# A change to a kernel

A Trainium2 kernel in Tile for eight cores. Each change is traced through the code before it is run; then its result is given, and at the end why.

## The inputs

The reference program's inputs, by name, type and shape, before any split over the cores:

~~~text
L0_attn_x: bfloat16 [1, 2048, 256]
L0_attn_w_qkv: bfloat16 [768, 256]
L0_attn_w_out: bfloat16 [256, 256]
L0_ffn_rg_w: bfloat16 [16, 256]
L0_ffn_ru_w: bfloat16 [16, 256]
L0_ffn_extra_scale: bfloat16 [16]
L0_ffn_extra_bias: bfloat16 [16]
L0_ffn_Wg: bfloat16 [16, 176, 256]
L0_ffn_Wu: bfloat16 [16, 176, 256]
L0_ffn_Wd: bfloat16 [16, 256, 176]
L0_ffn_Sg: bfloat16 [352, 256]
L0_ffn_Su: bfloat16 [352, 256]
L0_ffn_Sd: bfloat16 [256, 352]
L0_c: bfloat16 [1, 256]
L0_wmod: bfloat16 [256, 1536]
~~~

## The kernel

This version passes the check below. Lines that stand in the diff are not repeated here, as marked.

~~~python
import numpy as np
import ml_dtypes
from contextlib import ExitStack
from concourse import mybir
import concourse.bass as bass
BF = mybir.dt.bfloat16
F32 = mybir.dt.float32
AF = mybir.ActivationFunctionType
ALU = mybir.AluOpType
AX = mybir.AxisListType
NEG = -1.0e30
def input_shard_spec():
    return {}
def _tables():
    qa = np.arange(64)[:, None]
    ka = np.arange(128)[None, :]
    ok = (ka >= qa) & (ka <= qa + 64)
    std = np.where(ok, 0.0, NEG).astype(np.float32)
    first = np.where(ok & (ka >= 64), 0.0, NEG).astype(np.float32)
    tab = np.zeros((8, 128, 256), np.float32)
    for r in range(8):
        f = first if r == 0 else std
        tab[r, :, 0:128] = np.eye(128)
        tab[r, :, 128:192] = f.T
        tab[r, :, 192:256] = std.T
    p = np.arange(128)
    small = np.zeros((128, 18), np.float32)
    small[:, 0] = (p % 32) < 16
    small[:, 1] = (p % 32) >= 16
    small[:, 2:18] = np.arange(16)[None, :]
    exp16 = (np.arange(128)[None, :] // 8 == np.arange(16)[:, None]).astype(np.float32)
    return tab.astype(ml_dtypes.bfloat16), small, exp16.astype(ml_dtypes.bfloat16)
def kernel(tc, ins, outs):
    nc = tc.nc
    x = ins["L0_attn_x"]
    tab_np, small_np, exp_np = _tables()
    tab = nc.inline_tensor(tab_np, name="c_tab")
    small = nc.inline_tensor(small_np, name="c_small")
    exp16 = nc.inline_tensor(exp_np, name="c_exp16")
    with ExitStack() as es:
        es.enter_context(nc.allow_non_contiguous_dma(reason="weights in reduced layouts"))
        cst = es.enter_context(tc.tile_pool(name="cst", bufs=1))
        wk = es.enter_context(tc.tile_pool(name="wk", bufs=3))
        ps = es.enter_context(tc.tile_pool(name="ps", bufs=4, space=bass.MemoryType.PSUM))
        def bank(dt=F32, tag="b"):
            n = 512 if dt == F32 else 1024
            return ps.tile([128, n], dt, tag=tag, name="b" + tag)
        def ct(shape, dt, name):
            return cst.tile(shape, dt, name=name)
        pid = nc.sync.partition_id()
        xo = ct([128, 2, 256], BF, "xo")
        nc.sync.dma_start(out=xo[:], in_=x[0, bass.ds(pid * 256, 256), :].rearrange("(n p) d -> p n d", p=128))
        xh = ct([64, 256], BF, "xh")
        nc.sync.dma_start(out=xh[:], in_=x[0, bass.ds((pid * 256 + 1984) % 2048, 64), :])
        ctab = ct([128, 256], BF, "ctab")
        nc.sync.dma_start(out=ctab[:], in_=tab[bass.ds(pid, 1), :, :].rearrange("o p f -> (o p) f"))
        wm3 = ins["L0_wmod"][:, :].rearrange("(k p) f -> p k f", p=128)
# ... lines 58 to 71 stand in the diff
        for hh in range(2):
            for q in range(8):
                nc.sync.dma_start(
                    out=wd[hh][q:128:8, :, :], in_=ins["L0_ffn_Wd"][:, 128 * hh : 128 * hh + 128, 22 * q : 22 * q + 22]
                )
# ... lines 77 to 82 stand in the diff
        cc = ct([128, 2], BF, "cc")
        nc.scalar.dma_start(out=cc[:], in_=ins["L0_c"][0, :].rearrange("(k p) -> p k", p=128))
        nc.scalar.dma_start(out=wmod[:, :, 0:512], in_=wm3[:, :, 0:512])
        nc.scalar.preload_act_table_set("natural_log_exp_and_others")
        csm = ct([128, 18], F32, "csm")
        nc.gpsimd.dma_start(out=csm[:], in_=small[:, :])
        cex = ct([16, 128], BF, "cex")
        nc.gpsimd.dma_start(out=cex[:], in_=exp16[:, :])
        bias_sb = ct([128, 16], BF, "bias_sb")
# ... lines 92 to 97 stand in the diff
        warm = ct([128, 512], BF, "warm")
        nc.vector.memset(warm[:], 0.0)
        epsc = ct([128, 1], F32, "epsc")
        nc.vector.memset(epsc[:], 1e-5)
        mv = ct([128, 3, 2], F32, "mv")
        nc.vector.memset(mv[:], 1.0)
        ones = ct([128, 128], F32, "ones")
        nc.vector.memset(ones[:], 1.0)
        va = ct([128, 4, 16, 17], BF, "va")
        nc.gpsimd.memset(va[:], 1.0)
        def warm_up(n, rhs):
            pw = bank()
            for _ in range(n):
                nc.tensor.matmul(pw[:, 0 : rhs.shape[-1]], lhsT=warm[:, 0:128], rhs=rhs, start=True, stop=True)
        warm_up(8, warm[:])
        th = ct([128, 2], F32, "th")
        nc.scalar.activation(out=th[:], in_=cc[:], func=AF.Exp, scale=-1.0)
        s2 = ct([128, 2], F32, "s2")
        nc.vector.tensor_scalar(out=s2[:], in0=th[:], scalar1=1.0, scalar2=None, op0=ALU.add)
        nc.vector.reciprocal(out=s2[:], in_=s2[:])
        sc = ct([128, 2], BF, "sc")
        nc.vector.tensor_tensor(out=sc[:], in0=s2[:], in1=cc[:], op=ALU.mult)
        def mod_cols(js, tag):
            pm = bank(tag=tag)
            for n, j in enumerate(js):
                for k in range(2):
                    for kk in range(2):
                        nc.tensor.matmul(
                            pm[:, 2 * n + k : 2 * n + k + 1],
                            lhsT=wmod[:, kk, 256 * j + 128 * k : 256 * j + 128 * k + 128],
                            rhs=sc[:, kk : kk + 1],
                            start=(kk == 0),
                            stop=(kk == 1),
                        )
            return pm
        pmA = mod_cols((0, 1), "b")
        st = ct([128, 3, 6], F32, "st")
        rs = ct([128, 3], F32, "rs")
        lnv = ct([128, 3], F32, "lnv")
        srcs = [(xo[:, 0, :], 128), (xo[:, 1, :], 128), (xh[:], 64)]
        for n, (s_, np_) in enumerate(srcs):
            nc.vector.bn_stats(out=st[:np_, n, :], in_=s_)
        for n, (s_, np_) in enumerate(srcs):
            nc.vector.bn_aggr(out=mv[:np_, n, :], in_=st[:np_, n, :])
        modA = ct([128, 4], F32, "modA")
        nc.vector.tensor_copy(out=modA[:, 0:2], in_=pmA[:, 0:2])
        nc.vector.tensor_scalar(out=modA[:, 2:4], in0=pmA[:, 2:4], scalar1=1.0, scalar2=None, op0=ALU.add)
        nc.scalar.activation(out=lnv[:], in_=mv[:, :, 1], func=AF.Ln, bias=epsc[:])
        nc.scalar.activation(out=rs[:], in_=lnv[:], func=AF.Exp, scale=-0.5)
        xn = ct([128, 3, 256], BF, "xn")
        nmr = ct([128, 1], F32, "nmr")
        nc.vector.scalar_tensor_tensor(out=nmr[:], in0=mv[:, 1, 0:1], scalar=-1.0, in1=rs[:, 1:2], op0=ALU.mult, op1=ALU.mult)
        nc.scalar.activation(out=xn[:, 1, :], in_=xo[:, 1, :], func=AF.Identity, scale=rs[:, 1:2], bias=nmr[:])
        for n in (0, 2):
            s_, np_ = srcs[n]
# ... lines 153 to 166 stand in the diff
        def score_masks(cp):
            pbs[cp] = [bank(tag="sb"[cp]) for _ in range(4)]
            for g in range(4):
                nc.tensor.matmul(
                    pbs[cp][g][:].rearrange("p (s n q) -> p s n q", s=2, n=4),
                    lhsT=ident,
                    rhs=masks[cp].unsqueeze(2).to_broadcast([128, 2, 4, 64]),
                    start=True,
                    stop=False,
                    skip_group_check=True,
                )
        score_masks(0)
        hT = ct([128, 2, 320], BF, "hT")
        ptrs = [bank(BF) for _ in range(2)]
        for n in (0, 1):
            for k in range(2):
                nc.tensor.transpose(out=ptrs[k][:, 64 + 128 * n : 192 + 128 * n], in_=xn[:, n, 128 * k : 128 * k + 128], identity=ident)
        for k in range(2):
            nc.tensor.transpose(out=ptrs[k][:, 0:64], in_=xn[0:64, 2, 128 * k : 128 * k + 128], identity=ident[0:64, 0:64])
        nc.vector.tensor_scalar(
            out=hT[:, 0, :], in0=ptrs[0][:, 0:320], scalar1=modA[:, 2:3], scalar2=modA[:, 0:1], op0=ALU.mult, op1=ALU.add
        )
        nc.scalar.activation(out=hT[:, 1, :], in_=ptrs[1][:, 0:320], func=AF.Identity, scale=modA[:, 3:4], bias=modA[:, 1:2])
        kT = ct([128, 2, 320], BF, "kT")
        qP = ct([128, 2, 2, 256], BF, "qP")
        pk = [None, None]
        pq = [None, None]
        for m in range(2):
            pk[m] = bank()
            pq[m] = bank()
            for k in range(2):
                nc.tensor.matmul(
                    pk[m][:, 0:320], lhsT=wqkv[:, k, 256 + 128 * m : 384 + 128 * m], rhs=hT[:, k, :], start=(k == 0), stop=(k == 1)
                )
            for k in range(2):
                nc.tensor.matmul(
                    pq[m][:, 0:256], lhsT=wqkv[:, k, 128 * m : 128 * m + 128], rhs=hT[:, k, 64:320], start=(k == 0), stop=(k == 1)
                )
        nc.vector.tensor_copy(out=kT[:, 0, :], in_=pk[0][:, 0:320])
        nc.scalar.activation(out=qP[:, 0, 0, :], in_=pq[0][:, 0:256], func=AF.Copy, scale=even)
        nc.scalar.activation(out=qP[:, 0, 1, :], in_=pq[0][:, 0:256], func=AF.Copy, scale=odd)
        nc.vector.tensor_tensor(
            out=qP[:, 1],
            in0=pq[1][:, 0:256].unsqueeze(1).to_broadcast([128, 2, 256]),
            in1=csm[:, 0:2].unsqueeze(2).to_broadcast([128, 2, 256]),
            op=ALU.mult,
        )
        nc.scalar.copy(out=kT[:, 1, :], in_=pk[1][:, 0:320])
        def filler(n):
            pf = bank()
            for _ in range(n):
                nc.tensor.matmul(pf[:], lhsT=warm[:, 0:128], rhs=warm[:], start=True, stop=True)
        def scores(cp):
            for m in range(2):
                for s in range(2):
                    c = 2 * cp + s
                    for g in range(4):
                        pb5 = pbs[cp][g][:].rearrange("p (s m a q) -> p s m a q", s=2, m=2, a=2)
                        nc.tensor.matmul(
                            pb5[:, s, m],
                            lhsT=kT[32 * g : 32 * g + 32, m, 64 * c : 64 * c + 128],
                            rhs=qP[32 * g : 32 * g + 32, m, :, 64 * c : 64 * c + 64],
                            start=False,
                            stop=(m == 1 and s == 1),
                            skip_group_check=True,
                        )
            for g in range(4):
# ... lines 234 to 240 stand in the diff
                        nc.tensor.matmul(
                            pv[:, 256 * s : 256 * s + 256],
                            lhsT=hT[:, k, 64 * c : 64 * c + 128],
                            rhs=wqkv[:, k, 512:768],
                            start=(k == 0),
                            stop=(k == 1),
                        )
                nc.vector.tensor_copy(
                    out=va[:, 2 * vp : 2 * vp + 2, :, 0:16], in_=pv[:].rearrange("p (s h d) -> p s h d", s=2, h=16)
                )
        pos = [None, None]
        def weighted(cp):
            pos[cp] = bank(tag="s")
            po3 = pos[cp][:, 0:272].rearrange("p (h d) -> p h d", h=16)
            for g in range(4):
                for m in range(2):
                    for a in range(2):
                        h = 8 * m + 2 * g + a
                        for s in range(2):
                            nc.tensor.matmul(
                                po3[64 * s : 64 * s + 64, h, :],
                                lhsT=pTs[cp][:, g, s, m, a, :],
                                rhs=va[:, 2 * cp + s, h, :],
                                start=True,
# ... lines 265 to 296 stand in the diff
        on = ct([128, 2, 256], BF, "on")
        yn = ct([128, 2, 256], BF, "yn")
        rc = ct([128, 2, 16], F32, "rc")
        st2 = ct([128, 2, 6], F32, "st2")
        mv2 = ct([128, 2, 2], F32, "mv2")
        ve2 = ct([128, 2], F32, "ve2")
        r2_ = ct([128, 2], F32, "r2_")
        nm2 = ct([128, 2], F32, "nm2")
        paos = [None, None]
        def normalise(n):
            po3 = pos[n][:, 0:272].rearrange("p (h d) -> p h d", h=16)
            nc.vector.reciprocal(out=rc[:, n, :], in_=po3[:, :, 16])
            nc.vector.tensor_tensor(
                out=on[:, n, :].rearrange("p (h d) -> p h d", h=16),
                in0=po3[:, :, 0:16],
# ... lines 312 to 325 stand in the diff
            nc.vector.bn_stats(out=st2[:, n, :], in_=paos[n][:, 0:256])
            nc.vector.bn_aggr(out=mv2[:, n, :], in_=st2[:, n, :])
            nc.scalar.activation(out=ve2[:, n : n + 1], in_=mv2[:, n, 1:2], func=AF.Ln, bias=epsc[:])
            nc.scalar.activation(out=r2_[:, n : n + 1], in_=ve2[:, n : n + 1], func=AF.Exp, scale=-0.5)
        def norm2(n):
            nc.vector.scalar_tensor_tensor(
                out=nm2[:, n : n + 1], in0=mv2[:, n, 0:1], scalar=-1.0, in1=r2_[:, n : n + 1], op0=ALU.mult, op1=ALU.mult
            )
            nc.vector.tensor_scalar(
                out=yn[:, n, 0:128],
                in0=paos[n][:, 0:128],
                scalar1=mv2[:, n, 0:1],
                scalar2=r2_[:, n : n + 1],
                op0=ALU.subtract,
                op1=ALU.mult,
            )
            nc.scalar.activation(
                out=yn[:, n, 128:256], in_=paos[n][:, 128:256], func=AF.Identity, scale=r2_[:, n : n + 1], bias=nm2[:, n : n + 1]
            )
# ... lines 345 to 352 stand in the diff
                scalar1=modB[:, 2:3],
                scalar2=modB[:, 0:1],
                op0=ALU.mult,
                op1=ALU.add,
            )
# ... lines 358 to 419 stand in the diff
            nc.scalar.copy(out=x2[:, n, :], in_=paos[n][:, 0:256])
        gs = ct([128, 2, 16], F32, "gs")
        nc.vector.tensor_copy(out=gs[:], in_=pr4[:, :, 0, :])
        nc.vector.tensor_scalar(out=rt[:], in0=rt[:], scalar1=1.0, scalar2=None, op0=ALU.add)
        ug = ct([128, 2, 16], F32, "ug")
        nc.vector.tensor_tensor(out=ug[:], in0=pr4[:, :, 1, :], in1=gs[:], op=ALU.mult)
        nc.vector.reciprocal(out=rt[:], in_=rt[:])
        r2 = ct([128, 2, 16], F32, "r2")
        nc.vector.tensor_tensor(out=r2[:], in0=rt[:], in1=ug[:], op=ALU.mult)
        rm = ct([128, 2], F32, "rm")
        nc.vector.tensor_reduce(out=rm[:], in_=r2[:], axis=AX.X, op=ALU.max, apply_absolute_value=True, negate=True)
        r3 = ct([128, 2, 16], F32, "r3")
        nc.vector.scalar_tensor_tensor(out=r3[:], in0=r2[:], scalar=-1.0, in1=r2[:], op0=ALU.mult, op1=ALU.max)
        r5 = ct([128, 2, 16], F32, "r5")
        for n in range(2):
# ... lines 435 to 480 stand in the diff
        nc.vector.reciprocal(out=rinv[:], in_=rsum[:])
        prob = ct([128, 2, 16], F32, "prob")
        nc.vector.tensor_tensor(out=prob[:], in0=r5[:], in1=rinv[:].unsqueeze(2).to_broadcast([128, 2, 16]), op=ALU.mult)
        bia = ct([128, 2, 16], F32, "bia")
        nc.vector.tensor_tensor(out=bia[:], in0=prob[:], in1=bias_sb[:].unsqueeze(1).to_broadcast([128, 2, 16]), op=ALU.add)
        og = ct([128, 2, 16], F32, "og")
        nc.gpsimd.tensor_tensor(out=og[:], in0=prob[:], in1=scale_sb[:].unsqueeze(1).to_broadcast([128, 2, 16]), op=ALU.mult)
        nc.gpsimd.tensor_scalar(out=og[:], in0=og[:], scalar1=1.0, scalar2=None, op0=ALU.add)
        mx = ct([128, 2, 8], F32, "mx")
        ix = ct([128, 2, 8], mybir.dt.uint32, "ix")
        idxf = ct([128, 2, 8], F32, "idxf")
        for n in range(2):
# ... lines 493 to 502 stand in the diff
                in0=iota.unsqueeze(2).to_broadcast([128, 16, 4]),
# ... lines 504 to 544 stand in the diff
                    py[:, 0:128],
                    lhsT=hS[0:w, k3, 128 * n : 128 * n + 128],
                    rhs=sd[0:w, k3, 128 * hh : 128 * hh + 128],
                    start=(k3 == 0),
# ... lines 549 to 568 stand in the diff
~~~

## The check

Each version is built for the chip and then run in the instruction-level simulator with its race detector on. The run must end, and the outputs must be finite and agree with the reference within bounds. A version can fail by a data race, a semaphore race, a deadlock, NaN or inf, wrong values, a read of memory that it has not written, or a refusal by the build. The simulator fills memory that was never written with NaN and refuses most reads of bytes that still belong to an earlier tile. Tile gives a tile its slot at its first write; tiles of one tag take their slots in the order in which the code first writes them, while other ready work may be reordered; a deadlock over slots is found when the kernel is built.

## Change 1, to the kernel above

~~~diff
--- before.py
+++ after.py
@@ -58,14 +58,15 @@
         wmod = ct([128, 2, 1536], BF, "wmod")
         wqkv = ct([128, 2, 768], BF, "wqkv")
         nc.sync.dma_start_transpose(out=wqkv[:], in_=ins["L0_attn_w_qkv"][:, :])
+        nc.sync.dma_start(out=wmod[:, :, 512:1280], in_=wm3[:, :, 512:1280])
+        wgT = ct([128, 2, 2816], BF, "wgT")
+        nc.sync.dma_start_transpose(out=wgT[:], in_=ins["L0_ffn_Wg"][:, :, :].rearrange("e i h -> (e i) h"))
+        wuT = ct([128, 2, 2816], BF, "wuT")
+        nc.sync.dma_start_transpose(out=wuT[:], in_=ins["L0_ffn_Wu"][:, :, :].rearrange("e i h -> (e i) h"))
         sg = ct([128, 2, 352], BF, "sg")
         nc.sync.dma_start_transpose(out=sg[:], in_=ins["L0_ffn_Sg"][:, :])
         su = ct([128, 2, 352], BF, "su")
         nc.sync.dma_start_transpose(out=su[:], in_=ins["L0_ffn_Su"][:, :])
-        wgT = ct([128, 2, 2816], BF, "wgT")
-        nc.sync.dma_start_transpose(out=wgT[:], in_=ins["L0_ffn_Wg"][:, :, :].rearrange("e i h -> (e i) h"))
-        wuT = ct([128, 2, 2816], BF, "wuT")
-        nc.sync.dma_start_transpose(out=wuT[:], in_=ins["L0_ffn_Wu"][:, :, :].rearrange("e i h -> (e i) h"))
         sd = ct([128, 3, 256], BF, "sd")
         sd_cols = [(0, 0), (1, 128), (2, 224)]
         wd = [ct([128, 128, 22], BF, f"wd{hh}") for hh in range(2)]
@@ -77,6 +78,8 @@
                 if q in (2, 5, 7) and hh == 0:
                     k, c0 = sd_cols.pop(0)
                     nc.sync.dma_start_transpose(out=sd[:, k : k + 1, :], in_=ins["L0_ffn_Sd"][:, c0 : c0 + 128])
+            if hh == 0:
+                nc.sync.dma_start(out=wmod[:, :, 1280:1536], in_=wm3[:, :, 1280:1536])
         ident = ctab[:, 0:128]
         masks = [ctab[:, 128:256].rearrange("p (s q) -> p s q", s=2), ctab[:, 192:256].unsqueeze(1).to_broadcast([128, 2, 64])]
         es.enter_context(tc.manual_schedule(engines={mybir.EngineType.PE, mybir.EngineType.Activation, mybir.EngineType.DVE, mybir.EngineType.Pool}))
@@ -92,6 +95,11 @@
         nc.gpsimd.dma_start(out=bias_sb[:], in_=ins["L0_ffn_extra_bias"][:].unsqueeze(0).to_broadcast([128, 16]))
         scale_sb = ct([128, 16], BF, "scale_sb")
         nc.gpsimd.dma_start(out=scale_sb[:], in_=ins["L0_ffn_extra_scale"][:].unsqueeze(0).to_broadcast([128, 16]))
+        won = ct([128, 2, 256], BF, "won")
+        nc.gpsimd.dma_start(out=won[:], in_=ins["L0_attn_w_out"][:, :].rearrange("(b p) i -> p b i", p=128))
+        rn = ct([32, 256], BF, "rn")
+        nc.gpsimd.dma_start(out=rn[0:16, :], in_=ins["L0_ffn_rg_w"][:, :])
+        nc.gpsimd.dma_start(out=rn[16:32, :], in_=ins["L0_ffn_ru_w"][:, :])
         even = csm[:, 0:1]
         odd = csm[:, 1:2]
         iota = csm[:, 2:18]
@@ -153,14 +161,6 @@
             nc.vector.tensor_scalar(
                 out=xn[:np_, n, :], in0=s_, scalar1=mv[:np_, n, 0:1], scalar2=rs[:np_, n : n + 1], op0=ALU.subtract, op1=ALU.mult
             )
-        gate = ct([128, 3], F32, "gate")
-        nc.gpsimd.tensor_copy(out=gate[:], in_=rs[:])
-        nc.gpsimd.dma_start(out=wmod[:, :, 512:1536], in_=wm3[:, :, 512:1536])
-        won = ct([128, 2, 256], BF, "won")
-        nc.gpsimd.dma_start(out=won[:], in_=ins["L0_attn_w_out"][:, :].rearrange("(b p) i -> p b i", p=128))
-        rn = ct([32, 256], BF, "rn")
-        nc.gpsimd.dma_start(out=rn[0:16, :], in_=ins["L0_ffn_rg_w"][:, :])
-        nc.gpsimd.dma_start(out=rn[16:32, :], in_=ins["L0_ffn_ru_w"][:, :])
         warm_up(3, xo[:].rearrange("p n d -> p (n d)"))
         pTs = [ct([128, 4, 2, 2, 2, 64], BF, f"pT{cp}") for cp in range(2)]
         pbs = [None, None]
@@ -234,7 +234,7 @@
                 nc.scalar.activation(out=pTs[cp][:, g].rearrange("p s m a q -> p (s m a q)"), in_=pbs[cp][g][:], func=AF.Exp, scale=0.25)
         def values(vp):
             if True:
-                pv = bank(tag="s")
+                pv = bank(tag="bs"[vp])
                 for s in range(2):
                     c = 2 * vp + s
                     for k in range(2):
@@ -265,32 +265,40 @@
                                 stop=True,
                                 skip_group_check=True,
                             )
+        values(0)
         scores(0)
-        pmB = mod_cols((3, 4, 2, 5), "s")
-        modB = ct([128, 8], F32, "modB")
-        nc.vector.tensor_copy(out=modB[:], in_=pmB[:, 0:8])
+        pmB = mod_cols((3, 4, 2), "b")
+        modB = ct([128, 6], F32, "modB")
+        nc.vector.tensor_copy(out=modB[:], in_=pmB[:, 0:6])
         nc.vector.tensor_scalar(out=modB[:, 2:4], in0=pmB[:, 2:4], scalar1=1.0, scalar2=None, op0=ALU.add)
-        gr = modB[:, 4:8]
-        sgn = ct([128, 4], F32, "sgn")
-        nc.gpsimd.tensor_scalar(out=sgn[:], in0=gr, scalar1=0.0, scalar2=None, op0=ALU.is_ge)
-        low = ct([128, 4], F32, "low")
-        nc.gpsimd.tensor_scalar(out=low[:], in0=gr, scalar1=-0.25, scalar2=None, op0=ALU.min)
-        gcol = ct([128, 4], F32, "gcol")
-        nc.gpsimd.tensor_scalar(out=gcol[:], in0=gr, scalar1=0.25, scalar2=None, op0=ALU.max)
-        nc.gpsimd.tensor_tensor(out=gcol[:], in0=gcol[:], in1=low[:], op=ALU.subtract)
-        nc.gpsimd.tensor_tensor(out=gcol[:], in0=gcol[:], in1=sgn[:], op=ALU.mult)
-        nc.gpsimd.tensor_tensor(out=gcol[:], in0=gcol[:], in1=low[:], op=ALU.add)
-        gdiag = ct([128, 2, 128], F32, "gdiag")
-        for k in range(2):
-            nc.gpsimd.tensor_scalar(out=gdiag[:, k, :], in0=ident, scalar1=gcol[:, 2 + k : 3 + k], scalar2=None, op0=ALU.mult)
+        def gate_cols(gr, name):
+            sgn = ct([128, 2], F32, name + "s")
+            nc.gpsimd.tensor_scalar(out=sgn[:], in0=gr, scalar1=0.0, scalar2=None, op0=ALU.is_ge)
+            low = ct([128, 2], F32, name + "l")
+            nc.gpsimd.tensor_scalar(out=low[:], in0=gr, scalar1=-0.25, scalar2=None, op0=ALU.min)
+            gcol = ct([128, 2], F32, name)
+            nc.gpsimd.tensor_scalar(out=gcol[:], in0=gr, scalar1=0.25, scalar2=None, op0=ALU.max)
+            nc.gpsimd.tensor_tensor(out=gcol[:], in0=gcol[:], in1=low[:], op=ALU.subtract)
+            nc.gpsimd.tensor_tensor(out=gcol[:], in0=gcol[:], in1=sgn[:], op=ALU.mult)
+            nc.gpsimd.tensor_tensor(out=gcol[:], in0=gcol[:], in1=low[:], op=ALU.add)
+            return gcol
+        ga = gate_cols(modB[:, 4:6], "ga")
         score_masks(1)
         scores(1)
-        values(0)
         wos = ct([128, 2, 256], BF, "wos")
         for b in range(2):
-            nc.vector.tensor_scalar(out=wos[:, b, :], in0=won[:, b, :], scalar1=gcol[:, b : b + 1], scalar2=None, op0=ALU.mult)
+            nc.vector.tensor_scalar(out=wos[:, b, :], in0=won[:, b, :], scalar1=ga[:, b : b + 1], scalar2=None, op0=ALU.mult)
         values(1)
-        filler(2)
+        weighted(0)
+        pwo = bank(BF, tag="s")
+        for k in range(2):
+            for b in range(2):
+                nc.tensor.transpose(
+                    out=pwo[:, 256 * k + 128 * b : 256 * k + 128 * b + 128], in_=wos[:, b, 128 * k : 128 * k + 128], identity=ident
+                )
+        prw = bank(BF, tag="s")
+        for k in range(2):
+            nc.tensor.transpose(out=prw[:, 32 * k : 32 * k + 32], in_=rn[:, 128 * k : 128 * k + 128], identity=ident[0:32, 0:32])
         x2 = ct([128, 2, 256], F32, "x2")
         oT = ct([128, 2, 256], BF, "oT")
         gT = ct([128, 2, 256], BF, "gT")
@@ -312,14 +320,14 @@
                 in1=rc[:, n, :].unsqueeze(2).to_broadcast([128, 16, 16]),
                 op=ALU.mult,
             )
-        def project_a(n):
+        def flip(n):
             pot = bank(BF, tag="s")
             for k in range(2):
                 nc.tensor.transpose(out=pot[:, 128 * k : 128 * k + 128], in_=on[:, n, 128 * k : 128 * k + 128], identity=ident)
-            nc.vector.tensor_copy(out=oT[:, :, 128 * n : 128 * n + 128], in_=pot[:, 0:256].rearrange("p (k t) -> p k t", k=2))
             paos[n] = bank(tag="s")
             nc.tensor.matmul(paos[n][:, 0:256], lhsT=ident, rhs=xo[:, n, :], start=True, stop=False)
-        def project_b(n):
+            nc.vector.tensor_copy(out=oT[:, :, 128 * n : 128 * n + 128], in_=pot[:, 0:256].rearrange("p (k t) -> p k t", k=2))
+        def project(n):
             for k in range(2):
                 nc.tensor.matmul(paos[n][:, 0:256], lhsT=oT[:, k, 128 * n : 128 * n + 128], rhs=woG[:, k, :], start=False, stop=(k == 1))
         def stats2(n):
@@ -345,8 +353,6 @@
             p2 = [bank(BF) for _ in range(2)]
             for k in range(2):
                 nc.tensor.transpose(out=p2[k][:, 0:128], in_=yn[:, n, 128 * k : 128 * k + 128], identity=ident)
-            return p2
-        def norm2_out(n, p2):
             nc.vector.tensor_scalar(
                 out=gT[:, 0, 128 * n : 128 * n + 128],
                 in0=p2[0][:, 0:128],
@@ -358,62 +364,29 @@
             nc.scalar.activation(
                 out=gT[:, 1, 128 * n : 128 * n + 128], in_=p2[1][:, 0:128], func=AF.Identity, scale=modB[:, 3:4], bias=modB[:, 1:2]
             )
-        weighted(0)
-        pwo = bank(BF, tag="s")
-        for k in range(2):
-            for b in range(2):
-                nc.tensor.transpose(
-                    out=pwo[:, 256 * k + 128 * b : 256 * k + 128 * b + 128], in_=wos[:, b, 128 * k : 128 * k + 128], identity=ident
-                )
-        prw = bank(BF, tag="s")
-        for k in range(2):
-            nc.tensor.transpose(out=prw[:, 32 * k : 32 * k + 32], in_=rn[:, 128 * k : 128 * k + 128], identity=ident[0:32, 0:32])
+        normalise(0)
         woG = ct([128, 2, 256], BF, "woG")
-        nc.scalar.copy(out=woG[:].rearrange("p k o -> p (k o)"), in_=pwo[:, 0:512])
+        nc.vector.tensor_copy(out=woG[:].rearrange("p k o -> p (k o)"), in_=pwo[:, 0:512])
+        flip(0)
+        filler(1)
+        project(0)
+        weighted(1)
         rgu = ct([128, 2, 32], BF, "rgu")
         nc.scalar.copy(out=rgu[:].rearrange("p k e -> p (k e)"), in_=prw[:, 0:64])
-        weighted(1)
-        normalise(0)
-        filler(1)
-        project_a(0)
-        project_b(0)
+        stats2(0)
         normalise(1)
-        project_a(1)
-        project_b(1)
-        stats2(0)
+        flip(1)
+        project(1)
+        norm2(0)
         stats2(1)
         filler(3)
-        p20 = norm2(0)
-        p21 = norm2(1)
-        norm2_out(0, p20)
-        norm2_out(1, p21)
-        filler(1)
-        widths = ((0, 128), (128, 96), (224, 128))
-        hS = ct([128, 3, 256], BF, "hS")
-        pr = bank()
+        norm2(1)
+        filler(2)
+        pr = bank(tag="s")
         pr4 = pr[:, 0:64].rearrange("p (n a e) -> p n a e", n=2, a=2)
-        pgs = []
-        def router_scores(n):
+        for n in range(2):
             for k in range(2):
                 nc.tensor.matmul(pr4[:, n], lhsT=gT[:, k, 128 * n : 128 * n + 128], rhs=rgu[:, k, :], start=(k == 0), stop=(k == 1))
-        def shared(n, k3):
-            c0, w = widths[k3]
-            if n == 0:
-                pgs.append(bank(tag="sbs"[k3]))
-            for a, wt in enumerate((sg, su)):
-                for k in range(2):
-                    nc.tensor.matmul(
-                        pgs[k3][0:w, 256 * a + 128 * n : 256 * a + 128 * n + 128],
-                        lhsT=wt[:, k, c0 : c0 + w],
-                        rhs=gT[:, k, 128 * n : 128 * n + 128],
-                        start=(k == 0),
-                        stop=(k == 1),
-                    )
-        router_scores(0)
-        router_scores(1)
-        for k3 in range(3):
-            shared(0, k3)
-            shared(1, k3)
         rt = ct([128, 2, 16], F32, "rt")
         nc.scalar.activation(out=rt[:], in_=pr4[:, :, 0, :], func=AF.Exp, scale=-1.0)
         for n in range(2):
@@ -435,46 +408,78 @@
             nc.scalar.activation(out=r5[:, n, :], in_=r3[:, n, :], func=AF.Exp, bias=rm[:, n : n + 1])
         dum = ct([128, 2], F32, "dum")
         nc.scalar.activation(out=dum[:], in_=r5[:, :, 0], func=AF.Silu)
-        def shared_out(k3):
-            c0, w = widths[k3]
-            ssh = wk.tile([128, 256], BF, tag="ssh", name="ssh")
-            nc.scalar.activation(out=ssh[0:w, :], in_=pgs[k3][0:w, 0:256], func=AF.Silu)
-            nc.vector.tensor_tensor(out=hS[0:w, k3, :], in0=pgs[k3][0:w, 256:512], in1=ssh[0:w, :], op=ALU.mult)
         wg4 = wgT[:].rearrange("p k (r c) -> p k c r", c=22)
         wu4 = wuT[:].rearrange("p k (r c) -> p k c r", c=22)
-        hE = ct([128, 22, 256], BF, "hE")
-        cE = ct([128, 2, 256], BF, "cE")
-        def gate_up(pp):
+        hE = ct([128, 2, 22, 128], BF, "hE")
+        cE = ct([128, 2, 4, 128], BF, "cE")
+        widths = ((0, 128), (128, 96), (224, 128))
+        hS = ct([128, 3, 256], BF, "hS")
+        units = [(0, 4 * i) for i in range(5)] + [(None, 20)] + [(1, 4 * i) for i in range(5)]
+        def unit_view(t, u):
+            n, c0 = units[u]
+            return t[:, n, c0 : c0 + 4, :] if n is not None else t[:, :, 20:22, :]
+        def gate_up(u):
+            n, c0 = units[u]
             pgt = bank(tag="b")
             put = bank(tag="s")
             for pt_, w4 in ((pgt, wg4), (put, wu4)):
-                for s in range(2):
-                    for k in range(2):
-                        nc.tensor.matmul(
-                            pt_[:, 256 * s : 256 * s + 256], lhsT=w4[:, k, 2 * pp + s], rhs=gT[:, k, :], start=(k == 0), stop=(k == 1)
-                        )
+                if n is not None:
+                    for c in range(4):
+                        for k in range(2):
+                            nc.tensor.matmul(
+                                pt_[:, 128 * c : 128 * c + 128],
+                                lhsT=w4[:, k, c0 + c],
+                                rhs=gT[:, k, 128 * n : 128 * n + 128],
+                                start=(k == 0),
+                                stop=(k == 1),
+                            )
+                else:
+                    pv = pt_[:].rearrange("p (n s t) -> p s n t", n=2, s=2)
+                    for s in range(2):
+                        for k in range(2):
+                            nc.tensor.matmul(
+                                pv[:, s],
+                                lhsT=w4[:, k, c0 + s],
+                                rhs=gT[:, k, :].rearrange("p (n t) -> p n t", n=2),
+                                start=(k == 0),
+                                stop=(k == 1),
+                            )
             return pgt, put
-        def take_up(put, eng):
-            ub = wk.tile([128, 512], BF, tag="ub", name="ub")
-            if eng is nc.scalar:
-                nc.scalar.copy(out=ub[:], in_=put[:])
-            else:
-                nc.vector.tensor_copy(out=ub[:], in_=put[:])
-            return ub
         def act_gate(pgt):
             sl = wk.tile([128, 512], BF, tag="sl", name="sl")
             nc.scalar.activation(out=sl[:], in_=pgt[:], func=AF.Silu)
             return sl
-        def hidden(pp, up, sl):
-            nc.vector.tensor_tensor(out=hE[:, 2 * pp : 2 * pp + 2, :].rearrange("p s t -> p (s t)"), in0=up[:], in1=sl[:], op=ALU.mult)
-        def pair(pp):
-            pgt, put = gate_up(pp)
-            sl = act_gate(pgt)
-            hidden(pp, take_up(put, nc.scalar) if pp % 2 == 1 else put, sl)
-        def weigh(pp):
-            v = hE[:, 2 * pp : 2 * pp + 2, :]
-            nc.vector.tensor_tensor(out=v, in0=v, in1=cE[:], op=ALU.mult)
-        (pg0, pu0), (pg1, pu1) = gate_up(0), gate_up(1)
+        def hidden(u, up, sl):
+            if u % 2 == 1:
+                ub = wk.tile([128, 512], BF, tag="ub", name="ub")
+                nc.scalar.copy(out=ub[:], in_=up[:])
+                up = ub
+            a = 4 if units[u][0] is not None else 2
+            up3, sl3 = [v[:].rearrange("p (a c t) -> p a c t", a=512 // (a * 128), c=a) for v in (up, sl)]
+            dst = unit_view(hE, u)
+            if a == 4:
+                up3, sl3 = up3[:, 0], sl3[:, 0]
+            nc.vector.tensor_tensor(out=dst, in0=up3, in1=sl3, op=ALU.mult)
+        def unit(u):
+            pgt, put = gate_up(u)
+            hidden(u, put, act_gate(pgt))
+        def weigh(u):
+            n, _ = units[u]
+            c = cE[:, n] if n is not None else cE[:, :, 0:2, :]
+            v = unit_view(hE, u)
+            nc.vector.tensor_tensor(out=v, in0=v, in1=c, op=ALU.mult)
+        def shared(k3):
+            c0, w = widths[k3]
+            pg = bank(tag="bs"[k3 % 2])
+            for a, wt in enumerate((sg, su)):
+                for k in range(2):
+                    nc.tensor.matmul(
+                        pg[0:w, 256 * a : 256 * a + 256], lhsT=wt[:, k, c0 : c0 + w], rhs=gT[:, k, :], start=(k == 0), stop=(k == 1)
+                    )
+            ssh = wk.tile([128, 256], BF, tag="ssh", name="ssh")
+            nc.scalar.activation(out=ssh[0:w, :], in_=pg[0:w, 0:256], func=AF.Silu)
+            nc.vector.tensor_tensor(out=hS[0:w, k3, :], in0=pg[0:w, 256:512], in1=ssh[0:w, :], op=ALU.mult)
+        first = [gate_up(u) for u in range(3)]
         rsum = ct([128, 2], F32, "rsum")
         nc.vector.tensor_reduce(out=rsum[:], in_=r5[:], axis=AX.X, op=ALU.add)
         rinv = ct([128, 2], F32, "rinv")
@@ -493,10 +498,9 @@
             nc.vector.max(out=mx[:, n, :], in_=bia[:, n, :])
         for n in range(2):
             nc.vector.max_index(out=ix[:, n, :], in_max=mx[:, n, :], in_values=bia[:, n, :])
-        shared_out(0)
         nc.vector.tensor_copy(out=idxf[:], in_=ix[:])
-        shared_out(1)
         eq = ct([128, 2, 16, 4], F32, "eq")
+        hidden(0, first[0][1], act_gate(first[0][0]))
         for n in range(2):
             nc.vector.tensor_tensor(
                 out=eq[:, n],
@@ -504,41 +508,48 @@
                 in1=idxf[:, n, 0:4].unsqueeze(1).to_broadcast([128, 16, 4]),
                 op=ALU.is_equal,
             )
-        shared_out(2)
+        hidden(1, first[1][1], act_gate(first[1][0]))
         msk = ct([128, 2, 16], F32, "msk")
         nc.vector.tensor_reduce(out=msk[:], in_=eq[:], axis=AX.X, op=ALU.add)
-        hidden(0, pu0, act_gate(pg0))
         cf = ct([128, 2, 16], BF, "cf")
         nc.vector.tensor_tensor(out=cf[:], in0=og[:], in1=msk[:], op=ALU.mult)
-        hidden(1, take_up(pu1, nc.scalar), act_gate(pg1))
-        pair(2)
+        hidden(2, first[2][1], act_gate(first[2][0]))
+        unit(3)
+        unit(4)
         pc = bank(BF, tag="b")
         for n in range(2):
             nc.tensor.transpose(out=pc[0:16, 128 * n : 128 * n + 128], in_=cf[:, n, :], identity=ident)
         cT = ct([16, 256], BF, "cT")
         nc.vector.tensor_copy(out=cT[:], in_=pc[0:16, 0:256])
-        pair(3)
-        pe_ = bank(tag="s")
-        for s in range(2):
-            nc.tensor.matmul(pe_[:, 256 * s : 256 * s + 256], lhsT=cex[:], rhs=cT[:], start=True, stop=True)
-        nc.scalar.copy(out=cE[:].rearrange("p s t -> p (s t)"), in_=pe_[:])
-        pair(4)
-        for pp in range(3):
-            weigh(pp)
-        pgb = bank(tag="b")
-        nc.tensor.matmul(pgb[:, 0:256], lhsT=ones[:], rhs=gdiag[:].rearrange("p k d -> p (k d)"), start=True, stop=True)
-        gbB = ct([128, 256], F32, "gbB")
-        nc.scalar.copy(out=gbB[:], in_=pgb[:, 0:256])
-        pair(5)
-        for pp in range(3, 5):
-            weigh(pp)
-        for pp in range(6, 11):
-            pair(pp)
-            weigh(pp - 1)
+        unit(5)
+        for n in range(2):
+            pe_ = bank(tag="s")
+            nc.tensor.matmul(
+                pe_[:].rearrange("p (a t) -> p a t", a=4),
+                lhsT=cex[:],
+                rhs=cT[:, 128 * n : 128 * n + 128].unsqueeze(1).to_broadcast([16, 4, 128]),
+                start=True,
+                stop=True,
+            )
+            nc.scalar.copy(out=cE[:, n].rearrange("p a t -> p (a t)"), in_=pe_[:])
+            unit(6 + n)
+        for u in range(4):
+            weigh(u)
+        unit(8)
+        for u in range(4, 6):
+            weigh(u)
+        for k3 in range(3):
+            shared(k3)
+        unit(9)
+        for u in range(6, 9):
+            weigh(u)
+        unit(10)
+        weigh(9)
         weigh(10)
         ob0 = ct([128, 256], BF, "ob0")
         ob1 = [ct([128, 128], BF, f"ob1{hh}") for hh in range(2)]
-        for hh, n in ((0, 0), (1, 0), (0, 1), (1, 1)):
+        gbB = ct([128, 256], F32, "gbB")
+        def down(hh, n):
             py = bank(tag="bs"[hh])
             for k3, (c0, w) in enumerate(widths):
                 nc.tensor.matmul(
@@ -549,20 +560,39 @@
                     stop=False,
                 )
             for c in range(22):
-                nc.tensor.matmul(py[:, 0:128], lhsT=hE[:, c, 128 * n : 128 * n + 128], rhs=wd[hh][:, :, c], start=False, stop=(c == 21))
+                nc.tensor.matmul(py[:, 0:128], lhsT=hE[:, n, c, :], rhs=wd[hh][:, :, c], start=False, stop=(c == 21))
+            return py
+        def finish(hh, n, py):
             tt = wk.tile([128, 128], F32, tag="tt", name="tt")
             nc.vector.tensor_tensor(out=tt[:], in0=py[:, 0:128], in1=gbB[:, 128 * hh : 128 * hh + 128], op=ALU.mult)
-            nc.vector.tensor_tensor(
-                out=ob0[:, 128 * hh : 128 * hh + 128] if n == 0 else ob1[hh][:], in0=tt[:], in1=x2[:, n, 128 * hh : 128 * hh + 128], op=ALU.add
-            )
+            dst = ob0[:, 128 * hh : 128 * hh + 128] if n == 0 else ob1[hh][:]
+            nc.vector.tensor_tensor(out=dst, in0=tt[:], in1=x2[:, n, 128 * hh : 128 * hh + 128], op=ALU.add)
+        py00 = down(0, 0)
+        pmC = mod_cols((5,), "b")
+        modC = ct([128, 2], F32, "modC")
+        nc.vector.tensor_copy(out=modC[:], in_=pmC[:, 0:2])
+        gb = gate_cols(modC[:], "gb")
+        gdiag = ct([128, 2, 128], F32, "gdiag")
+        for k in range(2):
+            nc.gpsimd.tensor_scalar(out=gdiag[:, k, :], in0=ident, scalar1=gb[:, k : k + 1], scalar2=None, op0=ALU.mult)
+        py01 = down(0, 1)
+        pgb = bank(tag="b")
+        nc.tensor.matmul(pgb[:, 0:256], lhsT=ones[:], rhs=gdiag[:].rearrange("p k d -> p (k d)"), start=True, stop=True)
+        nc.scalar.copy(out=gbB[:], in_=pgb[:, 0:256])
+        finish(0, 0, py00)
+        finish(0, 1, py01)
+        for n in range(2):
+            finish(1, n, down(1, n))
         o4 = outs[0][0].rearrange("(r n p) d -> n p r d", r=8, p=128)
-        pieces = [(ob0, o4[0]), (ob1[0], o4[1][:, :, 0:128]), (ob1[1], o4[1][:, :, 128:256])]
-        every = [ct([128, 8, p.shape[-1]], BF, f"every{i}") for i, (p, _) in enumerate(pieces)]
+        every = [ct([128, 8, 256], BF, f"every{n}") for n in range(2)]
+        sends = [(every[0][:], ob0[:])] + [(every[1][:, :, 128 * hh : 128 * hh + 128], ob1[hh][:]) for hh in range(2)]
         with tc.collective(replica_groups=[list(range(8))], shared_outs=[e[:] for e in every], sems=3) as ccx:
             incs = [
-                ccx.remote_dma_broadcast_einops(e[:], p[:], remote_sem=sem, repeat="R p f -> S p R f")
-                for e, (p, _), sem in zip(every, pieces, ccx.sems)
+                ccx.remote_dma_broadcast_einops(dst, src, remote_sem=sem, repeat="R p f -> S p R f")
+                for (dst, src), sem in zip(sends, ccx.sems)
             ]
-            for e, (_, dst), sem, inc in zip(every, pieces, ccx.sems, incs):
-                ccx.wait_inc(sem, inc, acquire=[e[:]])
-                nc.sync.dma_start(out=dst, in_=e[:])
+            ccx.wait_inc(ccx.sems[0], incs[0], acquire=[every[0][:]])
+            nc.sync.dma_start(out=o4[0], in_=every[0][:])
+            for i in (1, 2):
+                ccx.wait_inc(ccx.sems[i], incs[i], acquire=[sends[i][0]])
+            nc.sync.dma_start(out=o4[1], in_=every[1][:])
~~~

### Trace

1. The hunks, in diff order.
 - Loads: `wmod` columns 512:1280 and 1280:1536 move to the sync queue. `wgT`/`wuT` now load before `sg`/`su`. `won` and `rn` load earlier on gpsimd, and the `gate` copy goes.
 - `values(vp)` takes tag `"bs"[vp]`. `values(0)` precedes `scores(0)`.
 - `pmB` covers blocks 3, 4, 2 in tag b; `gate_cols` makes `ga`.
 - `weighted(0)`, `pwo`, `prw` move up. `flip`/`project` replace `project_a`/`project_b`, and `norm2` is merged.
 - `pr` goes to tag s; the shared expert moves late.
 - `hE` becomes [128,2,22,128], `cE` becomes [128,2,4,128], and there are 11 `units`.
 - Block 5 (`pmC`, `gb`, `gdiag`, `pgb`) moves behind `down(0, 0)`.
 - The output uses two `every` tiles and three sends.

2. Weights. Are all `wmod` columns written before use? `mod_cols((0, 1))` reads 0:512 (scalar DMA). Blocks 2, 3, 4 read 512:1280. Block 5 reads 1280:1536, from the DMA under `if hh == 0`, which runs once. The three ranges are disjoint and cover 1536. `won`, and both 16-row halves of `rn`, are written under the same names before `wos` and `prw`. Removing `gate` removes only a delay, since no printed line reads it. Tile tracks the DMA completions, so a later or earlier issue is only timing.

3. PSUM budget: tags b and s, four slots each, one bank per tile, so eight banks. PE, ACT, DVE and Pool are under `manual_schedule`, so each is taken in code order. The question is whether any slot waits for a reader that stands behind a PE instruction itself waiting for that slot.

4. First trips. `score_masks(0)` holds all four s slots. `ptrs`, `pk` and `pq` cycle through b; their readers (`hT`, `kT`, `qP`) precede. `values(0)` takes a b slot, freed by the DVE copy into `va[:, 0:2]`. `pmB` takes another, freed by the `modB` copies. `score_masks(1)` then needs all four b slots. Every holder is read by DVE or ACT instructions that stand earlier and need no later PE work. `values(1)` in s waits for an Exp of `scores(0)`, already issued on ACT. This closes.

5. Middle of tag s: `values(1)`, `pos[0]`, `pwo`, `prw` fill the four. `flip(0)` needs two: `pot` can take the `values(1)` slot (the va copy is before `normalise(0)` on DVE), and `paos[0]` the slot of `pos[0]` or `pwo`. `weighted(1)` gets another of these, since `normalise(0)` and the `woG` copy both stand ahead of it. `prw` is freed by the `rgu` copy, which on ACT stands after the Exps of `scores(1)` only. `flip(1)` needs two more: `pot` of `flip(0)` is freed by the `oT` copy, and `prw` or `pos[1]` by `rgu` or `normalise(1)`. No cycle appears.

6. Does `filler(1)` between `flip(0)` and `project(0)` damage the open group in `paos[0]`? The Trainium skill's PSUM page says that a first matmul clears bits only over its own 2 KiB bank and the quadrants written. `filler` writes a tag b bank, and `paos[0]` is a live s bank. The partial sum survives.

7. Router and gates. `pr` takes an s slot beside `paos[0]` and `paos[1]`. `first` then needs three s slots: one is free, and the others come from the ACT `x2` copies and from the `rt`/`gs`/`ug` reads of `pr`. None depends on `gate_up`. Three b slots are free after `norm2` and `filler`. `unit(3)` takes a fourth of each. `unit(4)` waits for `act_gate` of unit 0 and `hidden(0)`, both earlier in code. `pc` waits for a gate bank read by an earlier Silu. `cf` is before `hidden(2)` on DVE, so the transpose is fed. The three-slot tags `sl` and `ub` are consumed by `hidden` in the order written.

8. Unit indices. Unit 0: `hE[:, 0, 0:4, :]`; unit 4: `hE[:, 0, 16:20, :]`; unit 5: `hE[:, :, 20:22, :]`; unit 10: `hE[:, 1, 16:20, :]`. Together they cover 2×22 columns once. Is unit 5 permuted? Its PSUM position is 256n+128s+t; `hidden` has a=2, giving a view of n, s, t, and the destination is [128,2,2,128] in n, c, t. They agree. For four columns, `up3[:, 0]` is [128,4,128]. Each k pair completes before the next start in its bank, so a bit clear does no harm. Even units read one PSUM input and one SBUF input, which the one-PSUM-input rule allows.

9. Weights per expert. `pe_` is viewed as [128,4,128], with the moving operand broadcast [16,4,128], 512 columns, one bank. `cE[:, n]` is written for both n before `weigh(0)`. The weigh calls are 0–3, 4–5, 6–8, 9, 10: each once, each after its `hidden`. `down` reads `hE[:, n, c, :]` for c 0..21 against `wd[hh][:, :, c]`, the same r,c split as `wg4`.

10. Shared expert: tags b, s, b; w = 128, 96, 128. `hS[0:w, k3, :]` is written for exactly the rows `down` reads. The two starts in a bank are sequential groups on disjoint columns.

11. Gates. `modB[:, 4:6]` is block 2, the third in (3, 4, 2). `gb` comes from `modC`, block 5. `modC` and `modB` are SBUF, so Pool never reads PSUM. The names `gas`, `gal`, `ga`, `gbs`, `gbl`, `gb` are distinct from the printed `gs`. No printed line still uses `gcol` or `gr`.

12. Tail slots: `py00`, `pmC`, `py01`, `pgb` are four b tiles, exactly the limit. Does `pgb` wait for `finish(0, 0)`, which needs `gbB`? The earlier tiles (units, shared) are all read already, so `pgb` finds the fourth slot or that of `pmC`, whose `modC` copy comes first. `down(1, n)` is in tag s. No cycle closes. `gbB` is written by ACT before the first `finish`.

13. Output. The sends write `every[0]` and the halves 0:128 and 128:256 of `every[1]`: disjoint, one semaphore each. The `every[1]` store follows `wait_inc` for i = 1 and 2, and its read overlaps both acquired slices, so both order it. `o4[n]` is [128,8,256], matching the tile. Whether the broadcast helper accepts a strided slice is not printed; the destination shape [128,8,128] fits `"R p f -> S p R f"`. The Trainium skill does not say more.

14. Weighing: SBUF growth is about 1 KiB for `cE`, with small tiles otherwise. No fault was found. The riskiest new access is the split landing in `every[1]`, closed by `acquire=[sends[i][0]]` for both halves before the store. Next is the exact fit of four b tiles at the end, closed by the `modC` copy preceding `pgb`. The forecast is a pass.

Verdict before the run: it passes the check (chance of passing: 80 in 100).

### Result

The version passed the check.

## Why change 1 passed

A near version deadlocked:

~~~text
concourse.bass_interp.DeadlockException: Deadlock detected!
Tile bs_264 (needed by I-265, InstMatmult from kernel.py::241) is waiting for a slot of tag 's' of pool 'ps' (bufs=4); all of that tag's slots are held by bs_226, bs_227, bs_228, bs_229.
If the tiles on a line above must be live at the same time, raise bufs= for their tag or give some of them another tag.
Core 0, ins I-266, InstMatmult from kernel.py::241 deadlocked waiting for instruction I-265, InstMatmult from kernel.py::241 to start in instruction I-266
Core 0, ins I-267, InstMatmult from kernel.py::241 deadlocked waiting for instruction I-266, InstMatmult from kernel.py::241 to start in instruction I-267
[cut]
~~~

From that version to this one:

~~~diff
--- before.py
+++ after.py
@@ -235,5 +235,5 @@
         def values(vp):
             if True:
-                pv = bank(tag="s")
+                pv = bank(tag="bs"[vp])
                 for s in range(2):
                     c = 2 * vp + s
~~~

The riskiest place is `values(0)` placed before `scores(0)`. `score_masks(0)` has already written `pbs[0]`, four tiles of tag "s", and `ps` has `bufs=4`. Their last readers are the Exp activations at the end of `scores(0)`, which themselves need PE matmuls of `scores(0)`. PE stands in `manual_schedule`, so those matmuls stay behind `values(0)`. A tag "s" tile at that point could never get a slot.

The line that avoids this is `pv = bank(tag="bs"[vp])`: for `vp` 0 it takes tag "b". The earlier "b" tiles there (`ptrs`, `pk`, `pq`) are read by DVE and ACT instructions that stand before `values(0)`. For `vp` 1 the tag is "s", but the Exps of `scores(0)` already stand earlier.

The near version had `pv = bank(tag="s")`, the only differing line. Its message says `bs_264`, needed by I-265, waits for tag 's' while `bs_226` to `bs_229` hold all four slots. The message gives no variable names, but its line 241 is the matmul in `values`, whose first call is `values(0)`, and the only tag "s" tiles written before that call are the four of `pbs[0]`. So `bs_264` is `pv` of `values(0)` and the four holders are `pbs[0]`. The deciding rule, slots per tag against an in-order engine, comes from the code and the message.

On a chip. No chip run of this version is shown, and a pass in the simulator leaves that open.

The trace in hindsight. The forecast was right. Step 4 decided it: it counts four "s" slots held by `score_masks(0)` and sends `values(0)` to "b". It does not spell out that "s" there would close a cycle, and step 14 names `every[1]` as the riskiest access instead. The recount of four slots per tag, of `cE` growth (1024 to 2048 bytes per partition) and of the 22 columns holds. Step 11 is false in "No printed line still uses `gcol` or `gr`": `gate_cols` has both, as a local and a parameter; what is gone is every use outside it. Step 13 rested on unprinted helper behaviour for a strided slice; the pass settles that the simulator accepts it. Steps 5, 7 and 12 on slots are borne out by the build.

To carry over. When a block that takes a new PSUM tile is moved ahead of the block that frees its tag on an in-order engine, count the live tiles of that tag at the new place and find whether the releasing reader needs matmuls that now stand behind it.
